# A change to a kernel

A Trainium2 kernel in raw Bass. Each change is traced through the code before it is run; then its result is given, and at the end why.

## The inputs

From the reference program:

~~~python
kernel_name = 'mk_gnn_preln_d2_gnn_r8_8da96c'
~~~

The reference program's inputs, by name, type and shape:

~~~text
x: float32 [1250, 512]
src: int32 [21250]
dst: int32 [21250]
edge_attr_20: float32 [21250, 20]
edge_attr_3: float32 [21250, 3]
edge_weight: float32 [21250]
L0_gnn_W_in2f_s: float32 [128, 128]
L0_gnn_W_in2f_v: float32 [128, 128]
L0_gnn_Wf1: float32 [20, 128]
L0_gnn_bf1: float32 [128]
L0_gnn_Wf2: float32 [128, 768]
L0_gnn_bf2: float32 [768]
L0_gnn_W1_s: float32 [256, 128]
L0_gnn_W1_v: float32 [256, 128]
L0_gnn_W2_s: float32 [128, 128]
L0_gnn_W2_v: float32 [128, 128]
L1_gnn_W1: float32 [128, 512]
L1_gnn_b1: float32 [128]
L1_gnn_W2: float32 [64, 128]
L1_gnn_b2: float32 [64]
L1_gnn_Wd1: float32 [128, 64]
L1_gnn_bd1: float32 [128]
L1_gnn_Wd2: float32 [256, 128]
L1_gnn_bd2: float32 [256]
L1_gnn_Wd3: float32 [512, 256]
L1_gnn_bd3: float32 [512]
~~~

## The kernel

This version passes the check below. Parts that the changes do not touch are left out, as marked.

~~~python
from contextlib import ExitStack
import numpy as np
import concourse.bass as bass
import concourse.mybir as mybir
F32 = mybir.dt.float32
BF16 = mybir.dt.bfloat16
F16 = mybir.dt.float16
I32 = mybir.dt.int32
U32 = mybir.dt.uint32
ALU = mybir.AluOpType
ACT = mybir.ActivationFunctionType
AX_X = mybir.AxisListType.X
P = 128
N = 1250
NB = (N + P - 1) // P
NPAD = NB * P
LAST = N - (NB - 1) * P
E = 21250
EP, EC = 125, 170
SW = 64
SB = NPAD // SW
HALF = NPAD // 2
GT = 3
GROUPS = 62
NT = GROUPS * GT
assert NT >= (E + SB * (P - 1)) // P and GROUPS % 2 == 0
NTX = NT + 3 * GT
D = 512
C = 128
RBF = 20
RW = 32
CO, SRCL, KEYS, KEYD, DST = 20, 24, 25, 26, 27
NOBODY = 2000.0
Y0 = float(1.0 / np.sqrt(4.0 * np.pi))
Y1 = float(np.sqrt(3.0 / (4.0 * np.pi)))
EPS = 1e-5
UN = 2 * GT
TW = NTX + NTX % 2
BC = 10
BATCHES = EC // BC
assert BATCHES % 2 == 1 and EC % BC == 0
def gnn_kernel(nc, a, out):
    ctx = ExitStack()
    with ctx:
        def sem(name):
            return ctx.enter_context(nc.semaphore(name))
        def keep(name, shape, dt):
            return ctx.enter_context(nc.sbuf_tensor(name, shape, dt))
        rec_dram = nc.dram_tensor("rec_dram", [E + 1, RW], F32).ap()
        node_dram = nc.dram_tensor("node_dram", [NPAD, D], F32).ap()
        AGG = keep("AGG", [P, SB, D], F32)
        AT = keep("AT", [P, SB, HALF], F32)
        X = keep("X", [P, NB, D], F32)
        EIDX = keep("EIDX", [P, NTX], U32)
        FLUSH = keep("FLUSH", [1, NT // UN], I32)
        BLOCK = keep("BLOCK", [1, NT + 1], I32)
        ident = keep("ident", [P, P], F32)
        onesf = keep("onesf", [P, P], F32)
# ... lines 59 to 64 left out
        w1v = keep("w1v", [P, 2, C], F32)
        w2s = keep("w2s", [P, C], F32)
        w2v = keep("w2v", [P, C], F32)
# ... lines 68 to 84 left out
def spread(ap, axis, n):
    shape = list(ap.shape)
    shape[axis] = n
    return ap.broadcast_to(shape)
class Chain:
    def __init__(self, engine, semaphore):
        self.engine, self.semaphore, self.count = engine, semaphore, 0
    def link(self, instruction):
        self.count += 1
        instruction.then_inc(self.semaphore, 1)
        self.engine.wait_ge(self.semaphore, self.count)
def prologue(nc, a, k):
    AGG, AT, X, EIDX, FLUSH = k["AGG"], k["AT"], k["X"], k["EIDX"], k["FLUSH"]
    ident, onesf = k["ident"], k["onesf"]
    rec_dram, node_dram = k["rec_dram"], k["node_dram"]
    w2p, bias3, ones3, wf1 = k["w2p"], k["bias3"], k["ones3"], k["wf1"]
    with ExitStack() as ctx:
        def sb(name, shape, dt):
            return ctx.enter_context(nc.sbuf_tensor("sort_" + name, shape, dt))
        def ps(name, shape, dt=F32):
            return ctx.enter_context(nc.psum_tensor("sort_" + name, shape, dt))
        def sem(name):
            return ctx.enter_context(nc.semaphore("sort_" + name))
        REC = sb("REC", [EP, EC, RW], F32)
# ... lines 109 to 119 left out
        tile = sb("tile", [EP, EC], BF16)
        maskflat = AT[:, :, :].rearrange("p b d -> p (b d)")[0:EP, 0:SB * EC]
        MASK = maskflat.rearrange("p (b c) -> p b c", b=SB)
        scanflat = AGG[:, :, :].rearrange("p b d -> p (b d)")[0:EP, 0:SB * EC]
        SCAN = scanflat.rearrange("p (b c) -> p b c", b=SB)
# ... lines 125 to 162 left out
        H = spare[:, 0:2 * D].rearrange("p (i d) -> p i d", i=2)
        HT = spare[:, 2 * D:4 * D].rearrange("p (i c n) -> p i c n", i=2, c=4)
        GS = spare[:, 4 * D:6 * D].rearrange("p (i d) -> p i d", i=2)
# ... lines 166 to 244 left out
        def _(act):
# ... lines 246 to 250 left out
            act.dma_start(k["bf1c"][:, :], a["L0_gnn_bf1"].rearrange("(p o) -> p o", o=1)).then_inc(s_weights, 16)
            for w, name in ((k["w1s"], "W1_s"), (k["w1v"], "W1_v")):
                act.dma_start(w[:, :, :], a["L0_gnn_" + name].rearrange("(f k) c -> f k c", k=2)).then_inc(s_weights, 16)
            for w, name in ((k["w2s"], "W2_s"), (k["w2v"], "W2_v")):
                act.dma_start(w[:, :], a["L0_gnn_" + name]).then_inc(s_weights, 16)
            act.dma_start(k["b1c"][:, :], a["L1_gnn_b1"].rearrange("(p o) -> p o", o=1)).then_inc(s_weights, 16)
# ... lines 257 to 265 left out
            act.wait_ge(s_const, 1)
            act.activation(std[:, :], mv[:, :, 1], ACT.Sqrt, bias=k["epsc"][:, 0:1]).then_inc(s_std, 1)
            act.wait_ge(s_norm2, 1)
            act.activation(norm[:, :], gain[:, :], ACT.Sqrt).then_inc(s_norm, 1)
            act.wait_ge(s_ln, 1)
            def normalise(b):
                if b >= 2:
                    act.wait_ge(s_ht, b - 1)
                act.activation(H[:, b % 2, :], X[:, b, :], ACT.Relu, bias=shift[:, b:b + 1],
                               scale=rstd[:, b:b + 1]).then_inc(s_h, 1)
            def turned(b):
                act.wait_ge(s_ht, b + 1)
                if b >= 2:
                    act.wait_ge(s_g, b - 1)
                act.copy(HT[:, b % 2, :, :].rearrange("p c n -> p (c n)"), psT[:, b % 2, :]).then_inc(s_htc, 1)
            normalise(0)
            normalise(1)
# ... lines 283 to 292 left out
            for n, dst in enumerate((k["w1T"][:, :, :].rearrange("p c n -> p (c n)"), None,
                                     k["wd3T"][:, 0, :], k["wd3T"][:, 1, :])):
                act.wait_ge(s_wt, n + 1)
                if dst is not None:
                    act.copy(dst, psW[:, :]).then_inc(s_wtc, 1)
                else:
                    act.copy(k["w2T"][:, :], psW[:, 0:SW])
                    act.copy(k["wd1T"][:, :], psW[:, P:2 * P])
                    act.copy(k["wd2T"][:, :], psW[:, 2 * P:4 * P]).then_inc(s_wtc, 1)
            def scale_lanes(n, r):
                act.wait_ge(s_lane, n + 1)
                act.activation(lpart[:, r, :, :], lhot[:, r, :, :], ACT.Copy, scale=partno[0:EP, :]).then_inc(s_part, 1)
# ... lines 305 to 310 left out
        def _(pool):
# ... lines 312 to 325 left out
            pool.iota(k["iota64"][:, :], [[1, SW]], base=0, channel_multiplier=0, allow_small_or_imprecise_dtypes=True)
            pool.iota(k["iotah"][:, :], [[1, HALF]], base=0, channel_multiplier=0, allow_small_or_imprecise_dtypes=True)
            chain.link(pool.memset(onesf[:, :], 1.0))
            chain.link(pool.affine_select(out=ident[:, :], in_=onesf[:, :], compare_op=ALU.is_equal, fill=0.0, base=0,
                                          pattern=[[-1, P]], channel_multiplier=1))
            pool.affine_select(out=upper[:, :], in_=onesf[:, :], compare_op=ALU.is_ge, fill=0.0, base=-1,
                               pattern=[[1, P]], channel_multiplier=-1).then_inc(s_const, 1)
            pool.wait_ge(s_const, 1)
# ... lines 334 to 336 left out
            pool.wait_ge(s_pos, 1)
            pool.memset(AT[:, :, :], 0.0).then_inc(p_zero, 1)
            pool.wait_ge(s_le, 1)
            for i in range(2):
# ... lines 341 to 345 left out
        def _(dve):
# ... lines 347 to 351 left out
            link(dve.tensor_scalar(tmpi[:, :], srci[:, :], SW - 1, None, ALU.bitwise_and))
            dve.tensor_scalar(hi[:, :], dsti[:, :], float(HALF), None, ALU.is_ge).then_inc(v_chain, 1)
            chain.count += 1
            dve.tensor_copy(REC[:, :, SRCL], tmpi[:, :]).then_inc(v_chain, 1)
            chain.count += 1
            link(dve.tensor_copy(REC[:, :, DST].bitcast(U32), dsti[:, :]))
            dve.scalar_tensor_tensor(out=REC[:, :, KEYS], in0=hi[:, :], scalar=float(SW), in1=REC[:, :, SRCL],
                                     op0=ALU.mult, op1=ALU.add)
            dve.scalar_tensor_tensor(out=REC[:, :, KEYD], in0=hi[:, :], scalar=-float(HALF), in1=dsti[:, :],
                                     op0=ALU.mult, op1=ALU.add)
            dve.wait_ge(s_iden, 1)
# ... lines 363 to 379 left out
            dve.wait_ge(s_std, 1)
            link(dve.reciprocal(rstd[:, :], std[:, :]))
            dve.scalar_tensor_tensor(out=shift[:, :], in0=mv[:, :, 0], scalar=-1.0, in1=rstd[:, :],
                                     op0=ALU.mult, op1=ALU.mult).then_inc(s_ln, 1)
# ... lines 384 to 386 left out
            link(dve.tensor_copy(ntf[:, :], nti[:, :]))
            link(dve.tensor_tensor_scan(incl[:, :], ntf[:, :], onesf[:, 0:SB], 0.0, ALU.add, ALU.mult))
            link(dve.tensor_tensor(excl[:, :], incl[:, :], ntf[:, :], ALU.subtract))
            link(dve.tensor_tensor(adj[:, :], psC[0:EP, 0:SB], cumx[:, :], ALU.subtract))
# ... lines 391 to 402 left out
            dve.wait_ge(s_norm, 1)
            link(dve.reciprocal(norm[:, :], norm[:, :]))
            link(dve.scalar_tensor_tensor(out=gain[:, :], in0=norm[:, :], scalar=Y1, in1=rcut[:, :],
                                          op0=ALU.mult, op1=ALU.mult))
# ... lines 407 to 440 left out
            dve.tensor_scalar(k["w1s"][:, 1, :], k["w1s"][:, 1, :], float(6 * C) ** -0.5, None, ALU.mult)
            dve.tensor_scalar(k["w1v"][:, :, :], k["w1v"][:, :, :], float(2 * C) ** -0.5, None, ALU.mult)
            dve.tensor_scalar(k["w2s"][:, :], k["w2s"][:, :], float(C) ** -0.5, None, ALU.mult)
            link(dve.tensor_scalar(k["w2v"][:, :], k["w2v"][:, :], float(C) ** -0.5, None, ALU.mult))
            dve.wait_ge(s_steps, 1)
            def one_hots(n, r):
                dve.wait_ge(s_hotfree, n + 1)
                cols = bass.ds(BC * n, BC)
                dve.tensor_tensor(lhot[:, r, :, :], steps[0:EP, 0:P, :],
                                  spread(lane[:, cols].rearrange("p (o c) -> p o c", o=1), 1, P),
                                  ALU.is_equal).then_inc(s_lane, 1)
                dve.tensor_tensor(thot[:, r, :, :], steps[0:EP, :, :],
                                  spread(tile[:, cols].rearrange("p (o c) -> p o c", o=1), 1, TW), ALU.is_equal)
                dve.wait_ge(s_lane, n + 1)
                dve.tensor_tensor(lcol[:, r, :, :], lhot[:, r, :, :],
                                  spread(colno[0:EP, cols].rearrange("p (o c) -> p o c", o=1), 1, P),
                                  ALU.mult).then_inc(s_hot, 1)
            with dve.Fori(0, BATCHES // 2) as i:
# ... lines 459 to 465 left out
        def _(pe):
            pe.wait_ge(s_cnt, 1)
            pe.wait_ge(s_iden, 1)
            pe.matmul(psC[0:EP, 0:SB], upper[0:EP, 0:EP], cnt[:, :], start=True, stop=True)
            pe.matmul(psC[:, SB:2 * SB], onesf[0:EP, :], cnt[:, :], start=True, stop=True).then_inc(s_tot, 1)
            def transposes(b):
                pe.wait_ge(s_h, b + 1)
                if b >= 2:
                    pe.wait_ge(s_htc, b - 1)
                h = H[:, b % 2, :]
                hv = h[:, C:D].rearrange("p (c i) -> p i c", i=3)
                pe.transpose(psT[:, b % 2, 0:P], h[:, 0:C], ident[:, :])
                for i in range(3):
                    last = pe.transpose(psT[:, b % 2, P * (i + 1):P * (i + 2)], hv[:, i, :], ident[:, :])
                last.then_inc(s_ht, 1)
# ... lines 481 to 499 left out
            for n, job in enumerate(jobs):
                if n:
                    pe.wait_ge(s_wtc, n)
                for src, at, rows in job:
                    last = pe.transpose(psW[:, at:at + rows], src, ident[0:rows, 0:rows])
                last.then_inc(s_wt, 1)
            pe.matmul(psE[:, 0:2 * TW], zeros[0:1, 0:P], zeros[0:1, 0:2 * TW], start=True, stop=False,
                      skip_group_check=True).then_inc(s_hotfree, 2)
            def place(n, r):
                pe.wait_ge(s_hot, n + 1)
                pe.wait_ge(s_part, n + 1)
                for c in range(BC):
                    pe.matmul(psE[:, 0:TW], lpart[:, r, :, c], thot[:, r, :, c], start=False, stop=False,
                              skip_group_check=True)
                    last = pe.matmul(psE[:, TW:2 * TW], lcol[:, r, :, c], thot[:, r, :, c], start=False, stop=False,
                                     skip_group_check=True)
                last.then_inc(s_hotfree, 1)
# ... lines 517 to 519 left out
            place(BATCHES - 1, 0)
            pe.matmul(psE[:, 0:2 * TW], zeros[0:1, 0:P], zeros[0:1, 0:2 * TW], start=False, stop=True,
                      skip_group_check=True).then_inc(s_perm, 1)
def edge_loop(nc, k):
    AGG, AT, EIDX, FLUSH, BLOCK = k["AGG"], k["AT"], k["EIDX"], k["FLUSH"], k["BLOCK"]
# ... lines 525 to 527 left out
    with ExitStack() as ctx:
        def sb(name, shape, dt):
            return ctx.enter_context(nc.sbuf_tensor("loop_" + name, shape, dt))
        def ps(name, shape, dt=F32):
            return ctx.enter_context(nc.psum_tensor("loop_" + name, shape, dt))
        def sem(name):
            return ctx.enter_context(nc.semaphore("loop_" + name))
# ... lines 535 to 545 left out
        khot = sb("khot", [P, 2, GT, P], BF16)
        dhot = sb("dhot", [P, 2, GT, HALF], BF16)
        along = sb("along", [P, 2, GT, C], F32)
        prod = sb("prod", [P, 2, 6, C], F32)
# ... lines 550 to 585 left out
            def gather_rec(q):
                for j in range(GT):
                    pool.indirect_dma_start(out=rec[:, q, j, :], out_offset=None, in_=rec_dram,
                                            in_offset=bass.IndirectOffsetOnAxis(ap=stage[:, q, j:j + 1], axis=0)
                                            ).then_inc(rec_in[q], 16)
            def gather_node(q):
                for j in range(GT):
                    pool.indirect_dma_start(out=node[:, q, j, :], out_offset=None, in_=node_dram,
                                            in_offset=bass.IndirectOffsetOnAxis(
                                                ap=rec[:, q, j, DST:DST + 1].bitcast(U32), axis=0)
                                            ).then_inc(node_in[q], 16)
# ... lines 597 to 621 left out
        def _(act):
            def attributes():
                for j in range(GT):
                    rows = slice(RW * j, RW * j + RBF)
                    last = act.copy(fT[rows, :], psF[rows, 0:P])
                last.then_inc(fT_ready, 1)
            def soften(n):
                act.wait_ge(z_ready, n + 1)
                act.wait_ge(h_ready, n + 1)
                act.activation(absz[:, :], psZ[:, 0:GT * P], ACT.Abs, bias=bf1c[:, 0:1]).then_inc(abs_done, 1)
                act.activation(relz[:, :], psZ[:, 0:GT * P], ACT.Relu, bias=bf1c[:, 0:1]).then_inc(z_used, 1)
                act.wait_ge(abs_done, n + 1)
                act.activation(expz[:, :], absz[:, :], ACT.Exp, scale=-1.0).then_inc(exp_done, 1)
                act.wait_ge(exp_done, n + 1)
                act.activation(logz[:, :], expz[:, :], ACT.Ln, bias=halfc[:, 0:1], scale=0.5).then_inc(soft_done, 1)
            def factors(q, n, tiles):
                act.wait_ge(hot_ready, n + 1)
                for j in tiles:
                    for c in range(4):
                        last = act.activation(shot[:, q, j, c, :], hot[:, q, j, :], ACT.Copy,
                                              scale=rec[:, q, j, CO + c:CO + c + 1])
                if tiles[-1] == GT - 1:
                    last.then_inc(shot_ready, 1)
            def begin_along(q):
                for j in range(GT):
                    last = act.activation(along[:, q, j, :], node[:, q, j, C:2 * C], ACT.Copy,
                                          scale=rec[:, q, j, CO + 1:CO + 2])
                last.then_inc(along_begun, 1)
            def empty(t):
                b = act.value_load(BLOCK[0:1, bass.ds(t, 1)], min_val=0, max_val=SB - 1)
                act.wait_ge(summed, t + 1)
                act.copy(AT[:, bass.ds(b, 1), 0:D].rearrange("p o d -> p (o d)"), psN[:, 0, :])
                act.copy(AT[:, bass.ds(b, 1), D:HALF].rearrange("p o d -> p (o d)"),
                         psN[:, 1, 0:HALF - D]).then_inc(counts_copied, 1)
                act.wait_ge(counts_copied, t + 1)
                act.copy(psN[:, 0, :], zerof[:, :])
                act.copy(psN[:, 1, 0:HALF - D], zerof[:, 0:HALF - D]).then_inc(counts_flushed, 1)
            def flush(t, ended):
                with act.If(ended > 0):
                    empty(t)
                with act.Else():
                    act.wait_ge(summed, t + 1)
                    act.sem_inc(counts_copied, 1)
                    act.sem_inc(counts_flushed, 1)
# ... lines 666 to 695 left out
            def number(q, n):
                dve.tensor_copy(stage[:, q, :], EIDX[:, bass.ds(GT * n, GT)]).then_inc(staged, 1)
            def hots(q, n):
                dve.tensor_tensor(hot[:, q, :, :], spread(iota64[:, :].rearrange("p (o w) -> p o w", o=1), 1, GT),
                                  spread(rec[:, q, :, SRCL:SRCL + 1], 2, SW), ALU.is_equal).then_inc(hot_ready, 1)
            def keys(q):
                for j in range(GT):
                    dve.tensor_scalar(khot[:, q, j, :], iotah[:, 0:P], rec[:, q, j, KEYS:KEYS + 1], None, ALU.is_equal)
                    last = dve.tensor_scalar(dhot[:, q, j, :], iotah[:, :], rec[:, q, j, KEYD:KEYD + 1], None,
                                             ALU.is_equal)
                last.then_inc(keys_ready, 1)
            def hidden(q, n, free=None):
                dve.wait_ge(soft_done, n + 1)
                dve.wait_ge(z_used, n + 1)
                dve.tensor_tensor(h[:, q, :], relz[:, :], logz[:, :], ALU.add).then_inc(h_ready, 1)
            def end_along(q, n):
                dve.wait_ge(along_begun, n + 1)
                for i in (1, 2):
                    for j in range(GT):
                        if i == 2:
                            dve.wait_ge(along_x, GT * n + j + 1)
                        last = dve.scalar_tensor_tensor(out=along[:, q, j, :], in0=node[:, q, j, C * (1 + i):C * (2 + i)],
                                                        scalar=rec[:, q, j, CO + 1 + i:CO + 2 + i],
                                                        in1=along[:, q, j, :], op0=ALU.mult, op1=ALU.add)
                        if i == 1:
                            last.then_inc(along_x, 1)
                last.then_inc(along_ready, 1)
            def products(q, j, r):
                xs = spread(node[:, q, j, 0:C].rearrange("p (o f) -> p o f", o=1), 1, 2)
                dve.tensor_tensor(prod[:, r, 0:2, :], psW[:, r, 0:2 * C].rearrange("p (k f) -> p k f", k=2), xs, ALU.mult)
                dve.tensor_tensor(prod[:, r, 2, :], psW[:, r, 2 * C:3 * C], along[:, q, j, :], ALU.mult)
                xv = node[:, q, j, C:D].rearrange("p (i f) -> p i f", i=3)
                wd = spread(psW[:, r, 3 * C:4 * C].rearrange("p (o f) -> p o f", o=1), 1, 3)
                dve.tensor_tensor(prod[:, r, 3:6, :], wd, xv, ALU.mult).then_inc(prod_done, 1)
            def empty(t):
                b = dve.value_load(BLOCK[0:1, bass.ds(t, 1)], min_val=0, max_val=SB - 1)
                dve.wait_ge(summed, t + 1)
                dve.tensor_copy(AGG[:, bass.ds(b, 1), :].rearrange("p o d -> p (o d)"), psA[:, :]).then_inc(copied, 1)
                dve.wait_ge(copied, t + 1)
                dve.memset(psA[:, :], 0.0).then_inc(flushed, 1)
            def flush(t, ended):
                with dve.If(ended > 0):
                    empty(t)
                with dve.Else():
                    dve.wait_ge(summed, t + 1)
                    dve.sem_inc(copied, 1)
                    dve.sem_inc(flushed, 1)
# ... lines 743 to 780 left out
        def _(pe):
            def turn(q):
                pe.transpose(psF[0:GT * RW, 0:P], rec[:, q, :, :].rearrange("p j w -> p (j w)"),
                             ident[:, :]).then_inc(rec_turned, 1)
            def z():
                for j in range(GT):
                    last = pe.matmul(psZ[:, P * j:P * (j + 1)], wf1[:, j, :], fT[:, :], start=True, stop=True)
                last.then_inc(z_ready, 1)
            def filter_(q, j, r):
                pe.matmul(psW[:, r, :], ones3[:, :], bias3[:, :], start=True, stop=False)
                pe.matmul(psW[:, r, :], h[:, q, P * j:P * (j + 1)], w2p[:, :, :].rearrange("p k f -> p (k f)"),
                          start=False, stop=True).then_inc(w_ready, 1)
            def open_sums(start, stop):
                pe.matmul(psA[:, :], zrow[:, 0:P], zrow[:, :], start=start, stop=stop, skip_group_check=True)
                pe.matmul(psN[:, 0, :], zrow[:, 0:P], zrow[:, :], start=start, stop=stop, skip_group_check=True)
                return pe.matmul(psN[:, 1, 0:HALF - D], zrow[:, 0:P], zrow[:, 0:HALF - D], start=start, stop=stop,
                                 skip_group_check=True)
            def add(dst, left, right):
                return pe.matmul(dst, left, right, start=False, stop=False, skip_group_check=True)
            def sums(q, j, r):
                def to(kind):
                    return psA[:, SW * kind:SW * (kind + 1)]
                add(to(0), prod[:, r, 0, :], shot[:, q, j, 0, :])
                add(psA[:, SW * 2:SW * 5], prod[:, r, 1, :], shot[:, q, j, 1:4, :].rearrange("p c w -> p (c w)"))
                add(to(1), prod[:, r, 2, :], hot[:, q, j, :])
                for i in range(3):
                    add(to(5 + i), prod[:, r, 3 + i, :], shot[:, q, j, 0, :])
            def counts(q, j):
                add(psN[:, 0, :], khot[:, q, j, :], dhot[:, q, j, 0:D])
                add(psN[:, 1, 0:HALF - D], khot[:, q, j, :], dhot[:, q, j, D:HALF]).then_inc(summed, 1)
            pe.wait_ge(zeroed, 2)
            open_sums(True, False).then_inc(summed, 1)
            pe.wait_ge(rec_in[0], 16 * GT)
            turn(0)
# ... lines 815 to 820 left out
            with pe.Fori(0, GROUPS // 2) as i:
                for q in range(2):
                    s = 2 * i + q
                    for j in range(GT):
# ... lines 825 to 841 left out
                        pe.wait_ge(flushed, t + 1)
                        sums(q, j, u % 2)
                        pe.wait_ge(counts_flushed, t + 1)
                        counts(q, j)
            pe.wait_ge(flushed, NT + 1)
            pe.wait_ge(counts_flushed, NT + 1)
            open_sums(False, True)
def epilogue(nc, out, k):
    AGG, AT, X, ident, onesf = k["AGG"], k["AT"], k["X"], k["ident"], k["onesf"]
    w1s, w1v, w2s, w2v = k["w1s"], k["w1v"], k["w2s"], k["w2v"]
    w1T, w2T, wd1T, wd2T, wd3T = k["w1T"], k["w2T"], k["wd1T"], k["wd2T"], k["wd3T"]
    b1c, b2c, bd1c, bd2c, bd3r, epsc, halfc = (k[n] for n in ("b1c", "b2c", "bd1c", "bd2c", "bd3r", "epsc", "halfc"))
    COLS = [(0, 512), (512, 512), (1024, 256)]
    OF = [range(0, 4), range(4, 8), range(8, 10)]
    TAIL = HALF - D
    CUT = 384
    CHUNKS = [range(0, NB // 2), range(NB // 2, NB)]
    with ExitStack() as ctx:
        def sb(name, shape, dt):
            return ctx.enter_context(nc.sbuf_tensor("end_" + name, shape, dt))
        def sem(name):
            return ctx.enter_context(nc.semaphore("end_" + name))
        ST = sb("ST", [P, NPAD], F32)
        VT = sb("VT", [P, 3, NPAD], F32)
# ... lines 866 to 872 left out
        H = sb("H", [P, 2, D], F32)
        dsum = sb("dsum", [P, HALF], F32)
        dinv = sb("dinv", [P, NPAD], F32)
        dcol = sb("dcol", [P, NB], F32)
        YO = sb("YO", [P, 2, D], F32)
        swap = sb("swap", [P, NB, HALF], F32)
        A = AT[:, :, :].rearrange("p (n two) c -> p n (two c)", two=2)
        agg = AGG[:, :, :].rearrange("p b d -> p (b d)")
        HT = agg[:, 0:4 * NPAD].rearrange("p (c n) -> p c n", c=4)
        N1 = agg[:, 4 * NPAD:5 * NPAD].rearrange("p (b f) -> p b f", b=NB)
        N2 = agg[:, 5 * NPAD:5 * NPAD + NB * SW].rearrange("p (b f) -> p b f", b=NB)
        vt = VT[:, :, :].rearrange("p i n -> p (i n)")
        Y2T = vt[:, 0:2 * NPAD].rearrange("p (m n) -> p m n", m=2)
        Y1T = vt[:, 2 * NPAD:3 * NPAD]
        H1T = ST[:, :]
        Z = absS[0:SW, :]
        SC = relS[:, :]
        bank = [ctx.enter_context(nc.psum_tensor(f"end_bank{i}", [P, D], F32)) for i in range(8)]
        SBANK, VBANK = bank[0:3], (bank[3], bank[6], bank[7], bank[2], bank[0], bank[1])
        XBANK = bank[4:6]
        TBANK, GBANK = (bank[1], bank[3]), (bank[0], bank[2])
        L1BANK, L2BANK = bank[4:7], (bank[1], bank[3], bank[7])
        Y1BANK, Y2BANK, Y3BANK = bank[4:7], (bank[0], bank[2]), (bank[7], bank[1], bank[3])
        s_mm, s_in = sem("s_mm"), sem("s_in")
        exp_ok, ln2_ok = sem("exp_ok"), sem("ln2_ok")
        v_mm, v_in = sem("v_mm"), sem("v_in")
        soft = sem("soft")
        loops = sem("loops")
        swapped = sem("swapped")
        restored = sem("restored")
        sum_dve = sem("sum_dve")
        sum_pool = sem("sum_pool")
        pool_chain = sem("pool_chain")
        v_chain = sem("v_chain")
        deg_mm = sem("deg_mm")
        dcol_sqrt, dcol_ok = sem("dcol_sqrt"), sem("dcol_ok")
        row_sqrt, dinv_ok = sem("row_sqrt"), sem("dinv_ok")
        x_mm, x_new = sem("x_mm"), sem("x_new")
        var_ok, std_ok, ln_ok = sem("var_ok"), sem("std_ok"), sem("ln_ok")
        h_ok = sem("h_ok")
        x_bias = sem("x_bias")
        tr, trc = sem("tr"), sem("trc")
        g1_mm, g1_in = sem("g1_mm"), sem("g1_in")
        l1_mm, l1_scaled, l1_in = sem("l1_mm"), sem("l1_scaled"), sem("l1_in")
        g2_mm, g2_in = sem("g2_mm"), sem("g2_in")
        l2_mm, l2_scaled, l2_in = sem("l2_mm"), sem("l2_scaled"), sem("l2_in")
        y1_mm, y1_in = sem("y1_mm"), sem("y1_in")
        y2_mm, y2_in = sem("y2_mm"), sem("y2_in")
        y3_mm, y3_in = sem("y3_mm"), sem("y3_in")
        s_out = [sem(f"s_out{i}") for i in range(2)]
        block = ctx.enter_context(nc.Block())
        @block.sync
        def _(sp):
            sp.wait_ge(loops, 1)
            sp.dma_start(swap[0:SW, :, :], AT[SW:P, 0::2, :]).then_inc(swapped, 16)
            sp.dma_start(swap[SW:P, :, :], AT[0:SW, 1::2, :]).then_inc(swapped, 16)
            for b in range(NB):
                sp.wait_ge(y3_in, b + 1)
                rows = P if b < NB - 1 else LAST
                sp.dma_start(out[b * P:b * P + rows, :], YO[0:rows, b % 2, :]).then_inc(s_out[b % 2], 16)
            for i in range(2):
                sp.wait_ge(s_out[i], 16 * (NB // 2))
        @block.gpsimd
        def _(pool):
            chain = Chain(pool, pool_chain)
            pool.wait_ge(loops, 1)
            chain.link(pool.tensor_tensor(dsum[:, CUT:HALF], AT[:, 0, CUT:HALF], AT[:, 1, CUT:HALF], ALU.add))
            for b in range(2, SB):
                chain.link(pool.tensor_tensor(dsum[:, CUT:HALF], dsum[:, CUT:HALF], AT[:, b, CUT:HALF], ALU.add))
            pool.sem_inc(sum_pool, 1)
        @block.tensor
        def _(pe):
            def sums(kind, c0, n):
                return AGG[:, c0 // SW:(c0 + n) // SW, SW * kind:SW * (kind + 1)]
            for m, (c0, w) in enumerate(COLS):
                pe.matmul(SBANK[m][:, 0:w], w1s[:, 0, :], sums(0, c0, w), start=True, stop=False)
                pe.matmul(SBANK[m][:, 0:w], w1s[:, 1, :], sums(1, c0, w), start=False, stop=True).then_inc(s_mm, 1)
            def vectors(m):
                c0, w = COLS[m]
                pe.wait_ge(s_in, 3)
                for i in range(3):
                    n = 3 * m + i
                    if n >= 6:
                        pe.wait_ge(v_in, n - 5)
                    v = VBANK[n % 6]
                    pe.matmul(v[:, 0:w], w1v[:, 0, :], sums(2 + i, c0, w), start=True, stop=False)
                    pe.matmul(v[:, 0:w], w1v[:, 1, :], sums(5 + i, c0, w), start=False, stop=True).then_inc(v_mm, 1)
            def degrees():
                pe.wait_ge(sum_dve, 1)
                pe.wait_ge(sum_pool, 1)
                pe.wait_ge(v_in, 9)
                for hf in range(2):
                    rows = slice(SW * hf, SW * hf + SW)
                    pe.matmul(bank[1 + 2 * hf][:, :], onesf[rows, :], dsum[rows, 0:D], start=True, stop=True)
                    pe.matmul(bank[2 * hf][:, 0:TAIL], onesf[rows, :], dsum[rows, D:HALF], start=True, stop=True)
                    for d in range(NB // 2):
                        last = pe.matmul(bank[2 * hf][:, TAIL + d:TAIL + d + 1], dsum[rows, d * P:(d + 1) * P],
                                         onesf[rows, 0:1], start=True, stop=True)
                last.then_inc(deg_mm, 1)
            def layer_rows(m):
                pe.wait_ge(soft, 1)
                pe.wait_ge(v_in, 3 * m + 3)
                for b in OF[m]:
                    if b == 6:
                        degrees()
                    if b >= 2:
                        pe.wait_ge(x_new, b - 1)
                    x, cols = XBANK[b % 2], slice(b * P, (b + 1) * P)
                    pe.matmul(x[:, 0:C], ST[:, cols], w2s[:, :], start=True, stop=True)
                    for i in range(3):
                        last = pe.matmul(x[:, C * (i + 1):C * (i + 2)], VT[:, i, cols], w2v[:, :], start=True, stop=True)
                    last.then_inc(x_mm, 1)
            vectors(0)
            vectors(1)
            layer_rows(0)
            vectors(2)
            layer_rows(1)
            layer_rows(2)
            def transposes(b):
                pe.wait_ge(h_ok, b + 1)
                if b >= 2:
                    pe.wait_ge(trc, b - 1)
                for c in range(4):
                    last = pe.transpose(TBANK[b % 2][:, P * c:P * (c + 1)], H[:, b % 2, P * c:P * (c + 1)], ident[:, :])
                last.then_inc(tr, 1)
            pe.wait_ge(dcol_sqrt, 1)
            pe.wait_ge(row_sqrt, 1)
            transposes(0)
            for b in range(NB):
                if b + 1 < NB:
                    transposes(b + 1)
                pe.wait_ge(trc, b + 1)
                if b >= 2:
                    pe.wait_ge(g1_in, b - 1)
                for c in range(4):
                    last = pe.matmul(GBANK[b % 2][:, 0:P], HT[:, c, b * P:(b + 1) * P], w1T[:, c, :],
                                     start=(c == 0), stop=(c == 3))
                last.then_inc(g1_mm, 1)
            def neighbours(banks, left, rows, m, done):
                c0, w = COLS[m]
                for b in range(NB):
                    last = pe.matmul(banks[m][0:rows, 0:w], left[:, b, :], A[:, b, c0:c0 + w],
                                     start=(b == 0), stop=(b == NB - 1))
                last.then_inc(done, 1)
            def second(m):
                pe.wait_ge(l1_in, m + 1)
                for b in OF[m]:
                    if b >= 2:
                        pe.wait_ge(g2_in, b - 1)
                    pe.matmul(GBANK[b % 2][:, 0:SW], H1T[:, b * P:(b + 1) * P], w2T[:, :], start=True,
                              stop=True).then_inc(g2_mm, 1)
            pe.wait_ge(g1_in, NB)
            pe.wait_ge(x_new, NB)
            pe.wait_ge(restored, 2)
            neighbours(L1BANK, N1, P, 0, l1_mm)
            neighbours(L1BANK, N1, P, 1, l1_mm)
            second(0)
            neighbours(L1BANK, N1, P, 2, l1_mm)
            second(1)
            second(2)
            def decode1(m):
                c0, w = COLS[m]
                pe.wait_ge(l2_in, m + 1)
                pe.matmul(Y1BANK[m][:, 0:w], wd1T[0:SW, :], Z[:, c0:c0 + w], start=True, stop=True).then_inc(y1_mm, 1)
            def decode2(m):
                c0, w = COLS[m]
                pe.wait_ge(y1_in, m + 1)
                for n in range(2):
                    if m:
                        pe.wait_ge(y2_in, 2 * m + n - 1)
                    pe.matmul(Y2BANK[n][:, 0:w], wd2T[:, P * n:P * n + P], Y1T[:, c0:c0 + w], start=True,
                              stop=True).then_inc(y2_mm, 1)
            def decode3(m):
                pe.wait_ge(y2_in, 2 * m + 2)
                for b in OF[m]:
                    if b >= 3:
                        pe.wait_ge(y3_in, b - 2)
                    y, cols = Y3BANK[b % 3], slice(b * P, (b + 1) * P)
                    pe.matmul(y[:, :], Y2T[:, 0, cols], wd3T[:, 0, :], start=True, stop=False)
                    pe.matmul(y[:, :], Y2T[:, 1, cols], wd3T[:, 1, :], start=False, stop=True).then_inc(y3_mm, 1)
            pe.wait_ge(g2_in, NB)
            neighbours(L2BANK, N2, SW, 0, l2_mm)
# ... lines 1055 to 1065 left out
            decode3(2)
        @block.scalar
        def _(act):
            act.preload_act_table_set("natural_log_exp_and_others")
            for m, (c0, w) in enumerate(COLS):
                act.wait_ge(s_mm, m + 1)
                act.activation(absS[:, c0:c0 + w], SBANK[m][:, 0:w], ACT.Abs)
                act.activation(relS[:, c0:c0 + w], SBANK[m][:, 0:w], ACT.Relu).then_inc(s_in, 1)
            act.wait_ge(s_in, 3)
            act.activation(absS[:, :], absS[:, :], ACT.Exp, scale=-1.0).then_inc(exp_ok, 1)
            act.wait_ge(exp_ok, 1)
            act.activation(absS[:, :], absS[:, :], ACT.Ln, bias=halfc[:, 0:1], scale=0.5).then_inc(ln2_ok, 1)
            n = 0
            for c0, w in COLS:
                for i in range(3):
                    act.wait_ge(v_mm, n + 1)
                    act.copy(VT[:, i, c0:c0 + w], VBANK[n % 6][:, 0:w]).then_inc(v_in, 1)
                    n += 1
            act.wait_ge(sum_dve, 1)
            act.wait_ge(sum_pool, 1)
            act.wait_ge(swapped, 32)
            act.copy(AT[0:SW, 1::2, :], swap[0:SW, :, :]).then_inc(restored, 1)
            act.wait_ge(deg_mm, 1)
            for hf in range(2):
                last = act.activation(dcol[:, NB // 2 * hf:NB // 2 * (hf + 1)], bank[2 * hf][:, TAIL:TAIL + NB // 2], ACT.Sqrt)
            last.then_inc(dcol_sqrt, 1)
            for hf in range(2):
                at = HALF * hf
                act.activation(dinv[:, at:at + D], bank[1 + 2 * hf][:, :], ACT.Sqrt)
                last = act.activation(dinv[:, at + D:at + HALF], bank[2 * hf][:, 0:TAIL], ACT.Sqrt)
            last.then_inc(row_sqrt, 1)
            def deviations(m):
                blocks = slice(CHUNKS[m][0], CHUNKS[m][-1] + 1)
                act.wait_ge(var_ok, m + 1)
                act.activation(std[:, blocks], mv[:, blocks, 1], ACT.Sqrt, bias=epsc[:, 0:1]).then_inc(std_ok, 1)
                act.wait_ge(ln_ok, m + 1)
            def normalise(b):
                if b == CHUNKS[1][0]:
                    deviations(1)
                if b >= 2:
                    act.wait_ge(tr, b - 1)
                act.activation(H[:, b % 2, :], X[:, b, :], ACT.Relu, bias=shift[:, b:b + 1],
                               scale=rstd[:, b:b + 1]).then_inc(h_ok, 1)
            def turned(b):
                act.wait_ge(tr, b + 1)
                act.copy(HT[:, :, b * P:(b + 1) * P],
                         TBANK[b % 2][:, :].rearrange("p (c n) -> p c n", c=4)).then_inc(trc, 1)
            deviations(0)
            normalise(0)
            normalise(1)
            turned(0)
            for b in range(NB):
                if b + 2 < NB:
                    normalise(b + 2)
                if b + 1 < NB:
                    turned(b + 1)
                if b == 0:
                    act.wait_ge(dcol_ok, 1)
                act.wait_ge(g1_mm, b + 1)
                act.activation(N1[:, b, :], GBANK[b % 2][:, 0:P], ACT.Copy, scale=dcol[:, b:b + 1]).then_inc(g1_in, 1)
            def first_out(m):
                c0, w = COLS[m]
                act.wait_ge(l1_scaled, m + 1)
                act.activation(H1T[:, c0:c0 + w], SC[:, c0:c0 + w], ACT.Relu, bias=b1c[:, 0:1]).then_inc(l1_in, 1)
            def second_in(m):
                for b in OF[m]:
                    act.wait_ge(g2_mm, b + 1)
                    act.activation(N2[:, b, :], GBANK[b % 2][:, 0:SW], ACT.Copy, scale=dcol[:, b:b + 1]).then_inc(g2_in, 1)
            first_out(0)
            first_out(1)
            second_in(0)
            first_out(2)
            second_in(1)
            second_in(2)
            def second_out(m):
                c0, w = COLS[m]
                act.wait_ge(l2_scaled, m + 1)
                act.activation(Z[:, c0:c0 + w], SC[0:SW, c0:c0 + w], ACT.Identity, bias=b2c[0:SW, 0:1]).then_inc(l2_in, 1)
            def decoded(m):
                c0, w = COLS[m]
                act.wait_ge(y1_mm, m + 1)
                act.activation(Y1T[:, c0:c0 + w], Y1BANK[m][:, 0:w], ACT.Relu, bias=bd1c[:, 0:1]).then_inc(y1_in, 1)
                for n in range(2):
                    act.wait_ge(y2_mm, 2 * m + n + 1)
                    act.activation(Y2T[:, n, c0:c0 + w], Y2BANK[n][:, 0:w], ACT.Relu,
                                   bias=bd2c[:, n:n + 1]).then_inc(y2_in, 1)
            second_out(0)
# ... lines 1153 to 1158 left out
        def _(dve):
            chain = Chain(dve, v_chain)
            for b in range(SB):
                hf = b * SW // HALF
                rows = slice(SW * hf, SW * hf + SW)
                col = b * SW - HALF * hf
                last = dve.tensor_tensor(AT[rows, b, col:col + SW], AT[rows, b, col:col + SW], ident[rows, rows], ALU.add)
            last.then_inc(loops, 1)
            dve.wait_ge(loops, 1)
            dve.tensor_reduce(dsum[:, 0:CUT], AT[:, :, 0:CUT].rearrange("p b n -> p n b"), AX_X, ALU.add).then_inc(sum_dve, 1)
            dve.wait_ge(ln2_ok, 1)
            dve.tensor_tensor(ST[:, :], relS[:, :], absS[:, :], ALU.add).then_inc(soft, 1)
            def update(b):
                x = XBANK[b % 2]
                dve.wait_ge(x_mm, b + 1)
                dve.tensor_tensor(X[:, b, 0:C], x[:, 0:C], X[:, b, 0:C], ALU.add)
                xv = X[:, b, C:D].rearrange("p (d i) -> p i d", i=3)
                dve.tensor_tensor(xv, x[:, C:D].rearrange("p (i d) -> p i d", i=3), xv, ALU.add).then_inc(x_new, 1)
                dve.wait_ge(x_new, b + 1)
                return dve.bn_stats(stats[:, b, :], X[:, b, :])
            def variances(m):
                for b in CHUNKS[m]:
                    last = dve.bn_aggr(mv[:, b, :], stats[:, b, :])
                last.then_inc(var_ok, 1)
            def scales(m):
                blocks = slice(CHUNKS[m][0], CHUNKS[m][-1] + 1)
                dve.wait_ge(std_ok, m + 1)
                chain.link(dve.reciprocal(rstd[:, blocks], std[:, blocks]))
                dve.scalar_tensor_tensor(out=shift[:, blocks], in0=mv[:, blocks, 0], scalar=-1.0, in1=rstd[:, blocks],
                                         op0=ALU.mult, op1=ALU.mult).then_inc(ln_ok, 1)
            for b in CHUNKS[0]:
                last = update(b)
            chain.link(last)
            variances(0)
            for b in CHUNKS[1]:
                last = update(b)
                if b == CHUNKS[1][1]:
                    scales(0)
                    dve.wait_ge(dcol_sqrt, 1)
                    dve.reciprocal(dcol[:, :], dcol[:, :]).then_inc(dcol_ok, 1)
            chain.link(last)
            variances(1)
            scales(1)
            dve.wait_ge(sum_pool, 1)
            dve.wait_ge(swapped, 32)
            dve.tensor_copy(AT[SW:P, 0::2, :], swap[SW:P, :, :]).then_inc(restored, 1)
            dve.wait_ge(row_sqrt, 1)
            dve.reciprocal(dinv[:, :], dinv[:, :]).then_inc(dinv_ok, 1)
            dve.wait_ge(h_ok, NB)
            dve.tensor_tensor(X[:, :, :], X[:, :, :], spread(bd3r[:, :].rearrange("p (o d) -> p o d", o=1), 1, NB),
                              ALU.add).then_inc(x_bias, 1)
            dve.wait_ge(dinv_ok, 1)
            for m, (c0, w) in enumerate(COLS):
                dve.wait_ge(l1_mm, m + 1)
                dve.tensor_tensor(SC[:, c0:c0 + w], L1BANK[m][:, 0:w], dinv[:, c0:c0 + w], ALU.mult).then_inc(l1_scaled, 1)
            for m, (c0, w) in enumerate(COLS):
                dve.wait_ge(l2_mm, m + 1)
                dve.wait_ge(l1_in, m + 1)
                dve.tensor_tensor(SC[0:SW, c0:c0 + w], L2BANK[m][0:SW, 0:w], dinv[0:SW, c0:c0 + w],
                                  ALU.mult).then_inc(l2_scaled, 1)
            dve.wait_ge(x_bias, 1)
            for b in range(NB):
                dve.wait_ge(y3_mm, b + 1)
                if b >= 2:
                    dve.wait_ge(s_out[b % 2], 16 * (b // 2))
                dve.tensor_tensor(YO[:, b % 2, :], Y3BANK[b % 3][:, :], X[:, b, :], ALU.add).then_inc(y3_in, 1)
_INS = ["x", "src", "dst", "edge_attr_20", "edge_attr_3", "edge_weight",
# ... lines 1226 to 1229 left out
def kernel(**inputs):
# ... lines 1231 to 1233 left out
    from concourse.bass_utils import run_bass_kernel_spmd as _run
    nc = _bacc.Bacc("TRN2", target_bir_lowering=False, num_devices=1)
    arrays, args = {}, {}
    for name in _INS:
        v = _np.ascontiguousarray(inputs[name])
        arrays[f"in_{name}_dram"] = v
        args[name] = nc.dram_tensor(f"in_{name}_dram", v.shape, _mybir.dt.from_np(v.dtype), kind="ExternalInput").ap()
    out = nc.dram_tensor("out_0_dram", (N, D), _mybir.dt.float32, kind="ExternalOutput").ap()
# ... lines 1242 to 1245 left out
~~~

## The check

Each version is built for the chip and then run in the instruction-level simulator with its race detector on. The run must end, and the outputs must be finite and agree with the reference within bounds. A version can fail by a data race, a semaphore race, a deadlock, NaN or inf, wrong values, a read of memory that it has not written, or a refusal by the build. The simulator fills memory that was never written with NaN and refuses most reads of bytes that still belong to an earlier tile.

## Change 1, to the kernel above

~~~diff
--- before.py
+++ after.py
@@ -890,6 +890,7 @@
         bank = [ctx.enter_context(nc.psum_tensor(f"end_bank{i}", [P, D], F32)) for i in range(8)]
         SBANK, VBANK = bank[0:3], (bank[3], bank[6], bank[7], bank[2], bank[0], bank[1])
         XBANK = bank[4:6]
+        DBANK = ((bank[4], bank[5]), (bank[6], bank[7]))
         TBANK, GBANK = (bank[1], bank[3]), (bank[0], bank[2])
         L1BANK, L2BANK = bank[4:7], (bank[1], bank[3], bank[7])
         Y1BANK, Y2BANK, Y3BANK = bank[4:7], (bank[0], bank[2]), (bank[7], bank[1], bank[3])
@@ -904,7 +905,7 @@
         sum_pool = sem("sum_pool")
         pool_chain = sem("pool_chain")
         v_chain = sem("v_chain")
-        deg_mm = sem("deg_mm")
+        dcol_mm, deg_mm = sem("dcol_mm"), sem("deg_mm")
         dcol_sqrt, dcol_ok = sem("dcol_sqrt"), sem("dcol_ok")
         row_sqrt, dinv_ok = sem("row_sqrt"), sem("dinv_ok")
         x_mm, x_new = sem("x_mm"), sem("x_new")
@@ -947,47 +948,51 @@
             for m, (c0, w) in enumerate(COLS):
                 pe.matmul(SBANK[m][:, 0:w], w1s[:, 0, :], sums(0, c0, w), start=True, stop=False)
                 pe.matmul(SBANK[m][:, 0:w], w1s[:, 1, :], sums(1, c0, w), start=False, stop=True).then_inc(s_mm, 1)
-            def vectors(m):
-                c0, w = COLS[m]
-                pe.wait_ge(s_in, 3)
+            def vectors(n):
+                c0, w = COLS[n // 3]
+                i, v = n % 3, VBANK[n % 6]
+                if n >= 6:
+                    pe.wait_ge(v_in, n - 5)
+                pe.matmul(v[:, 0:w], w1v[:, 0, :], sums(2 + i, c0, w), start=True, stop=False)
+                pe.matmul(v[:, 0:w], w1v[:, 1, :], sums(5 + i, c0, w), start=False, stop=True).then_inc(v_mm, 1)
+            def layer_row(b):
+                pe.wait_ge(v_in, 3 * (b // 4) + 3)
+                if b >= 2:
+                    pe.wait_ge(x_new, b - 1)
+                x, cols = XBANK[b % 2], slice(b * P, (b + 1) * P)
+                pe.matmul(x[:, 0:C], ST[:, cols], w2s[:, :], start=True, stop=True)
                 for i in range(3):
-                    n = 3 * m + i
-                    if n >= 6:
-                        pe.wait_ge(v_in, n - 5)
-                    v = VBANK[n % 6]
-                    pe.matmul(v[:, 0:w], w1v[:, 0, :], sums(2 + i, c0, w), start=True, stop=False)
-                    pe.matmul(v[:, 0:w], w1v[:, 1, :], sums(5 + i, c0, w), start=False, stop=True).then_inc(v_mm, 1)
+                    last = pe.matmul(x[:, C * (i + 1):C * (i + 2)], VT[:, i, cols], w2v[:, :], start=True, stop=True)
+                last.then_inc(x_mm, 1)
             def degrees():
                 pe.wait_ge(sum_dve, 1)
                 pe.wait_ge(sum_pool, 1)
-                pe.wait_ge(v_in, 9)
+                pe.wait_ge(x_new, NB)
                 for hf in range(2):
                     rows = slice(SW * hf, SW * hf + SW)
-                    pe.matmul(bank[1 + 2 * hf][:, :], onesf[rows, :], dsum[rows, 0:D], start=True, stop=True)
-                    pe.matmul(bank[2 * hf][:, 0:TAIL], onesf[rows, :], dsum[rows, D:HALF], start=True, stop=True)
                     for d in range(NB // 2):
-                        last = pe.matmul(bank[2 * hf][:, TAIL + d:TAIL + d + 1], dsum[rows, d * P:(d + 1) * P],
+                        last = pe.matmul(GBANK[hf][:, d:d + 1], dsum[rows, d * P:(d + 1) * P],
                                          onesf[rows, 0:1], start=True, stop=True)
+                last.then_inc(dcol_mm, 1)
+                for hf in range(2):
+                    rows, (wide, narrow) = slice(SW * hf, SW * hf + SW), DBANK[hf]
+                    pe.matmul(wide[:, :], onesf[rows, :], dsum[rows, 0:D], start=True, stop=True)
+                    last = pe.matmul(narrow[:, 0:TAIL], onesf[rows, :], dsum[rows, D:HALF], start=True, stop=True)
                 last.then_inc(deg_mm, 1)
-            def layer_rows(m):
-                pe.wait_ge(soft, 1)
-                pe.wait_ge(v_in, 3 * m + 3)
-                for b in OF[m]:
-                    if b == 6:
-                        degrees()
-                    if b >= 2:
-                        pe.wait_ge(x_new, b - 1)
-                    x, cols = XBANK[b % 2], slice(b * P, (b + 1) * P)
-                    pe.matmul(x[:, 0:C], ST[:, cols], w2s[:, :], start=True, stop=True)
-                    for i in range(3):
-                        last = pe.matmul(x[:, C * (i + 1):C * (i + 2)], VT[:, i, cols], w2v[:, :], start=True, stop=True)
-                    last.then_inc(x_mm, 1)
-            vectors(0)
-            vectors(1)
-            layer_rows(0)
-            vectors(2)
-            layer_rows(1)
-            layer_rows(2)
+            pe.wait_ge(s_in, 3)
+            for n in range(3):
+                vectors(n)
+            pe.wait_ge(soft, 1)
+            layer_row(0)
+            layer_row(1)
+            for n in range(3, 6):
+                vectors(n)
+                layer_row(n - 1)
+            for n in range(6, 9):
+                layer_row(n - 1)
+                vectors(n)
+            layer_row(8)
+            layer_row(9)
             def transposes(b):
                 pe.wait_ge(h_ok, b + 1)
                 if b >= 2:
@@ -995,11 +1000,12 @@
                 for c in range(4):
                     last = pe.transpose(TBANK[b % 2][:, P * c:P * (c + 1)], H[:, b % 2, P * c:P * (c + 1)], ident[:, :])
                 last.then_inc(tr, 1)
+            transposes(0)
+            transposes(1)
+            degrees()
             pe.wait_ge(dcol_sqrt, 1)
-            pe.wait_ge(row_sqrt, 1)
-            transposes(0)
             for b in range(NB):
-                if b + 1 < NB:
+                if 2 <= b + 1 < NB:
                     transposes(b + 1)
                 pe.wait_ge(trc, b + 1)
                 if b >= 2:
@@ -1022,7 +1028,7 @@
                     pe.matmul(GBANK[b % 2][:, 0:SW], H1T[:, b * P:(b + 1) * P], w2T[:, :], start=True,
                               stop=True).then_inc(g2_mm, 1)
             pe.wait_ge(g1_in, NB)
-            pe.wait_ge(x_new, NB)
+            pe.wait_ge(row_sqrt, 1)
             pe.wait_ge(restored, 2)
             neighbours(L1BANK, N1, P, 0, l1_mm)
             neighbours(L1BANK, N1, P, 1, l1_mm)
@@ -1081,19 +1087,18 @@
                     act.wait_ge(v_mm, n + 1)
                     act.copy(VT[:, i, c0:c0 + w], VBANK[n % 6][:, 0:w]).then_inc(v_in, 1)
                     n += 1
-            act.wait_ge(sum_dve, 1)
-            act.wait_ge(sum_pool, 1)
-            act.wait_ge(swapped, 32)
-            act.copy(AT[0:SW, 1::2, :], swap[0:SW, :, :]).then_inc(restored, 1)
-            act.wait_ge(deg_mm, 1)
-            for hf in range(2):
-                last = act.activation(dcol[:, NB // 2 * hf:NB // 2 * (hf + 1)], bank[2 * hf][:, TAIL:TAIL + NB // 2], ACT.Sqrt)
-            last.then_inc(dcol_sqrt, 1)
-            for hf in range(2):
-                at = HALF * hf
-                act.activation(dinv[:, at:at + D], bank[1 + 2 * hf][:, :], ACT.Sqrt)
-                last = act.activation(dinv[:, at + D:at + HALF], bank[2 * hf][:, 0:TAIL], ACT.Sqrt)
-            last.then_inc(row_sqrt, 1)
+            def column_roots():
+                act.wait_ge(dcol_mm, 1)
+                for hf in range(2):
+                    last = act.activation(dcol[:, NB // 2 * hf:NB // 2 * (hf + 1)], GBANK[hf][:, 0:NB // 2], ACT.Sqrt)
+                last.then_inc(dcol_sqrt, 1)
+            def row_roots():
+                act.wait_ge(deg_mm, 1)
+                for hf in range(2):
+                    at = HALF * hf
+                    act.activation(dinv[:, at:at + D], DBANK[hf][0][:, :], ACT.Sqrt)
+                    last = act.activation(dinv[:, at + D:at + HALF], DBANK[hf][1][:, 0:TAIL], ACT.Sqrt)
+                last.then_inc(row_sqrt, 1)
             def deviations(m):
                 blocks = slice(CHUNKS[m][0], CHUNKS[m][-1] + 1)
                 act.wait_ge(var_ok, m + 1)
@@ -1119,6 +1124,10 @@
                     normalise(b + 2)
                 if b + 1 < NB:
                     turned(b + 1)
+                if b == 0:
+                    column_roots()
+                if b == 4:
+                    row_roots()
                 if b == 0:
                     act.wait_ge(dcol_ok, 1)
                 act.wait_ge(g1_mm, b + 1)
@@ -1194,13 +1203,15 @@
                 last = update(b)
                 if b == CHUNKS[1][1]:
                     scales(0)
-                    dve.wait_ge(dcol_sqrt, 1)
-                    dve.reciprocal(dcol[:, :], dcol[:, :]).then_inc(dcol_ok, 1)
             chain.link(last)
             variances(1)
+            dve.wait_ge(dcol_sqrt, 1)
+            dve.reciprocal(dcol[:, :], dcol[:, :]).then_inc(dcol_ok, 1)
             scales(1)
+            dve.wait_ge(sum_dve, 1)
             dve.wait_ge(sum_pool, 1)
             dve.wait_ge(swapped, 32)
+            dve.tensor_copy(AT[0:SW, 1::2, :], swap[0:SW, :, :]).then_inc(restored, 1)
             dve.tensor_copy(AT[SW:P, 0::2, :], swap[SW:P, :, :]).then_inc(restored, 1)
             dve.wait_ge(row_sqrt, 1)
             dve.reciprocal(dinv[:, :], dinv[:, :]).then_inc(dinv_ok, 1)
~~~

### Trace

1. Hunks in order.
- `DBANK = ((bank[4], bank[5]), (bank[6], bank[7]))` is a new alias for the row degree sums.
- `dcol_mm` is a new semaphore.
- PE: `vectors` is now per product n (0..8) and `layer_row` per block b. `degrees` is split, with columns in `GBANK` (banks 0, 2) and rows in `DBANK`. Its guard is `x_new` NB instead of `v_in` 9.
- PE: `transposes(0)` and `transposes(1)` precede `degrees()`. The `row_sqrt` wait moves to before `neighbours` and replaces `x_new`.
- ACT: the `AT` restore is removed, and the roots become `column_roots` (b == 0) and `row_roots` (b == 4).
- DVE: the `dcol` reciprocal moves after `variances(1)`. A second `AT` copy and a `sum_dve` wait are added.

2. Products and banks. `VBANK` is banks 3, 6, 7, 2, 0, 1. PE waits `s_in` 3 once, so banks 0..2 (SBANK) are read out before n=3 writes bank 2. n=6 writes bank 3 after `v_in` 1, n=7 bank 6 after 2, n=8 bank 7 after 3. Each equals the copy that drained that bank. The index `c0, w = COLS[n // 3]`, `i = n % 3` matches the nested order in which ACT copies.

3. Does each `layer_row` read finished `VT` columns? The wait is `3 * (b // 4) + 3`. Blocks 0..3 (columns 0..511) wait 3, blocks 4..7 wait 6, and blocks 8, 9 wait 9. `ST` is covered by the single `pe.wait_ge(soft, 1)` before `layer_row(0)`. XBANK reuse waits `x_new` b-1: block 2 in bank 4 waits 1, and block 9 in bank 5 waits 8, which is update(7). That closes it.

4. Can the interleave deadlock? The PE order is v0 v1 v2 L0 L1 v3 L2 v4 L3 v5 L4 L5 v6 L6 v7 L7 v8 L8 L9.
- `soft` needs `ln2_ok`, which ACT gives before any `v_mm` wait.
- L4 needs `v_in` 6, and v5 precedes it.
- L7 needs `x_new` 6, from update(5).
- DVE runs update(6) (x_mm 7, from L6) and then enters `scales(0)`, waiting for `std_ok` 1. ACT gives that after nine copies and `var_ok` 1. The ninth needs v8, after L7, whose `x_new` 6 is already given.
- L8 needs `x_new` 7, incremented in update(6) before `scales(0)`. L9 needs 8, from update(7), after `scales(0)`, which is free by then.
No cycle appears.

5. The early transposes. `transposes(0)` waits `h_ok` 1 and writes bank 1, last read as n=5. `transposes(1)` writes bank 3, last read as n=6. PE has seen `v_in` 9 at L8. Both H slots come from ACT after `ln_ok` 1, which follows `scales(0)`. `X[:, 0]` and `X[:, 1]` are final by then, and DVE is meanwhile writing only blocks 7..9. `HT` overwrites `AGG` in `turned(0)` only after `tr` 1, and PE runs matmuls in program order, so all `sums` reads are complete.

6. Degrees, columns. Banks 0 and 2 were last read for n=4 and n=3, covered by `v_in` 9 already waited at L8 and L9. The five single-column matmuls per half each have start and stop set. A start clears bits but keeps data, by the Trainium skill's PSUM page, so earlier columns survive. That page also names a collision between TensorE writes of different row tiles in one bank. Half 0 (rows 0..63) uses bank 0 and half 1 (rows 64..127) uses bank 2, so they stay apart. ACT reads `GBANK[hf][:, 0:NB // 2]`, exactly columns 0..4 as written.

7. Degrees, rows. Half 0 writes banks 4 and 5, half 1 banks 6 and 7. Banks 4 and 5 were last read by update(8) and update(9), and `x_new` 10 covers both, since it rides the second addition of each block. Banks 6 and 7 were read as n=7 and n=8, under `v_in` 9. Widths are 512 and 128 fp32, each within one bank. The halves again differ in bank.

8. Is `GBANK` reused before ACT has read it? PE's first g1 matmul into bank 0 is after `pe.wait_ge(dcol_sqrt, 1)`. That increment is on the second Sqrt, the one reading bank 2. ScalarE is strict FIFO, so the first has read bank 0. The first write of bank 2 is at b=1. Closed.

9. ACT loop by hand.
- b=0: normalise(2) waits `tr` 1 and turned(1) waits `tr` 2, both before `degrees` on PE. Then `column_roots` waits `dcol_mm`, needing `x_new` 10. DVE reaches update(9) without waiting for this. Next is `dcol_ok`: DVE, after `variances(1)`, waits `dcol_sqrt`, already given, and inverts. `g1_mm` 1 needs `trc` 1, from turned(0).
- PE at b=0 evaluates `2 <= 1`, false, so block 1 is not transposed twice. At b=1 it does transposes(2), with `h_ok` 3 and `trc` 1 available.
- b=3: `deviations(1)` waits `var_ok` 2 and then `ln_ok` 2. DVE's `scales(1)` is behind the `dcol` reciprocal only, and `dcol_sqrt` was given at b=0.
- b=4: normalise(6) waits `tr` 5 and turned(5) waits `tr` 6. PE gets there with `h_ok` 6 and `g1_in` 2. `row_roots` waits `deg_mm`, issued long before.
- b=9: no normalise or turned. `g1_mm` 10 needs `trc` 10, from turned(9) at b=8.

10. Are banks 4..7 safe until `row_roots` at b=4? PE transposes in 1 and 3 and multiplies in 0 and 2. The next writer of 4..6 is `neighbours(L1BANK...)`, after `row_sqrt` 1, and bank 7 is only used later. `row_sqrt` sits on the fourth Sqrt, FIFO after the others.

11. The moved `AT` restore. Readers of the raw `AT` are the DVE reduction (`sum_dve`), Pool (`sum_pool`, incremented once, after the last chain wait) and two DMAs. DVE now waits all three, with `swapped` 32 being the full count of both DMAs. The copy writes `AT[0:SW, 1::2, :]` from `swap[0:SW]`, as the ACT line did, and its operands are SBUF on the same partitions. The other copy touches partitions 64..127, so they are disjoint. `restored` still totals 2 and PE waits 2.

12. Could DVE's tail block? After the restores it waits `row_sqrt`, given by ACT at b=4, which needs only `ln_ok` 2 and PE progress, both earlier. `h_ok` 10 follows at b=7. `neighbours` needs `restored` 2, incremented before DVE's `row_sqrt` wait. The removed `x_new` NB wait on PE is subsumed by `degrees`.

13. `dcol` and `dinv` bytes. ACT writes `dcol`, DVE inverts it after `dcol_sqrt`, and ACT reads after `dcol_ok` at b=0. `second_in` reads later still. `dinv` is inverted after `row_sqrt` and DVE waits `dinv_ok` before the l1 scaling. The `v_chain` order (links 1..4) is unchanged.

14. The left-out lines at 1055-1065 and 1153-1158 are untouched later decoding and are not judged. Sqrt, Relu and Copy now alternate more; the build places table loads, so that costs at most time.

15. Weighing: no fault was found. The riskiest new access is the row degree write into banks 4 and 5 shared with XBANK. It is closed by `pe.wait_ge(x_new, NB)`, and the later reuse by `pe.wait_ge(row_sqrt, 1)`. The version is expected to pass.

Verdict before the run: it passes the check (chance of passing: 91 in 100).

### Result

The version passed the check.

## Why change 1 passed

A near version failed with a data race:

~~~text
PsumBankConflict: PSUM bank conflict (core 0): Activation READ(end_bank5) and the earlier PE WRITE(end_bank5) both use PSUM bank 5, partitions 0-31, and nothing orders them: the earlier instruction is PE instruction #2645 and engine Activation is only synchronized with PE instructions through #2643.
Prior Instruction I-2062 :  PE Matmult out=[dt.float32@end_bank5_set:[[512, 128], [1, 128]]] in=[dt.float32@end_dsum_set+512:[[640, 64], [1, 128]], dt.float32@onesf_set:[[128, 64], [1, 128]]] start_tensor_calc=True stop_tensor_calc=True tile_size=(64, 128) tile_position=(0, 0) 
[cut]
~~~

From that version to this one:

~~~diff
--- before.py
+++ after.py
@@ -970,7 +970,7 @@
                 pe.wait_ge(x_new, NB)
                 for hf in range(2):
-                    rows, (wide, narrow) = slice(SW * hf, SW * hf + SW), DBANK[hf]
+                    rows = slice(SW * hf, SW * hf + SW)
                     for d in range(NB // 2):
-                        last = pe.matmul(narrow[:, TAIL + d:TAIL + d + 1], dsum[rows, d * P:(d + 1) * P],
+                        last = pe.matmul(GBANK[hf][:, d:d + 1], dsum[rows, d * P:(d + 1) * P],
                                          onesf[rows, 0:1], start=True, stop=True)
                 last.then_inc(dcol_mm, 1)
@@ -1004,4 +1004,5 @@
             transposes(1)
             degrees()
+            pe.wait_ge(dcol_sqrt, 1)
             for b in range(NB):
                 if 2 <= b + 1 < NB:
@@ -1090,6 +1091,5 @@
                 act.wait_ge(dcol_mm, 1)
                 for hf in range(2):
-                    last = act.activation(dcol[:, NB // 2 * hf:NB // 2 * (hf + 1)], DBANK[hf][1][:, TAIL:TAIL + NB // 2],
-                                          ACT.Sqrt)
+                    last = act.activation(dcol[:, NB // 2 * hf:NB // 2 * (hf + 1)], GBANK[hf][:, 0:NB // 2], ACT.Sqrt)
                 last.then_inc(dcol_sqrt, 1)
             def row_roots():
@@ -1206,7 +1206,7 @@
             chain.link(last)
             variances(1)
-            scales(1)
             dve.wait_ge(dcol_sqrt, 1)
             dve.reciprocal(dcol[:, :], dcol[:, :]).then_inc(dcol_ok, 1)
+            scales(1)
             dve.wait_ge(sum_dve, 1)
             dve.wait_ge(sum_pool, 1)
~~~

The weak place is the split of `degrees()`. `dcol_mm` releases ACT into `column_roots()` while PE goes straight on to the row sums, with no wait between. That is safe only if the two use different banks. The column sums go to `GBANK[hf][:, d:d + 1]`, banks 0 and 2. The row sums go to `DBANK`, banks 4 to 7.

In the near version the column sums sat in `narrow[:, TAIL + d:TAIL + d + 1]`, bank 5 for half 0. ACT read bank 5 after waiting only for `dcol_mm`, while PE went on to write `narrow[:, 0:TAIL]` in the same bank; in the reported run that write came first, and nothing ordered the two. The message names PE #2645 with output 128 columns wide in `end_bank5` and input `end_dsum_set+512`, which is that row matmul. ACT was synchronized only through #2643, which by count is the last column matmul. The columns are disjoint, but the message states the conflict by bank and partitions. The Trainium skill's PSUM page gives the same rule: two engines on one bank and quadrant collide, at disjoint columns too.

Moving to `GBANK` creates a new reuse: g1 matmuls write banks 0 and 2. The added `pe.wait_ge(dcol_sqrt, 1)` before the loop covers it, since that increment is on the second Sqrt of a FIFO engine. Banks 4 to 6 are held by `pe.wait_ge(row_sqrt, 1)`. A chip run of either version: not run.

The trace in hindsight. Steps 6, 7 and 8 decided the bank conflict: columns in banks 0 and 2, rows in 4 to 7, and the g1 reuse held by `dcol_sqrt`. The trace never put the near version's question outright, whether ACT's column read can overlap PE's row writes; its bank lists answer it all the same. Its choice of riskiest access, the row write into the XBANK banks, was closed correctly by `x_new` NB, but the run shows that the column and row split was the tighter place. The pass agrees with the deadlock traces of steps 4, 9 and 12. Step 14 sets aside left-out lines and rests table placement on the build.

To carry over. When one group of matmuls is split so that another engine may read the first part early, check that the part still being written lies in other PSUM banks, not just other columns, and that the next writer of the early bank waits for the reader.
